# A change to a kernel

A Trainium2 kernel in raw Bass. Each change is traced through the code before it is run; then its result is given, and at the end why.

## The inputs

The reference program's inputs, by name, type and shape:

~~~text
L0_attn_hidden_states: float32 [2, 4096, 256]
L0_attn_Wq: float32 [256, 256]
L0_attn_Wk: float32 [256, 256]
L0_attn_Wv: float32 [256, 256]
L0_attn_Wo: float32 [256, 256]
L0_attn_norm_w: float32 [32]
L0_ffn_Wg: float32 [8, 256, 256]
L0_ffn_Wu: float32 [8, 256, 256]
L0_ffn_Wd: float32 [8, 256, 256]
L0_ffn_Wr: float32 [256, 8]
L0_ffn_temperature: float32 [1]
~~~

## The kernel

This version passes the check below. Parts that the changes do not touch are left out, as marked.

~~~python
import math
from contextlib import ExitStack
import concourse.bass as bass
from concourse import mybir
B, S, HID = 2, 4096, 256
H, D = 8, 32
E, INNER = 8, 256
P = 128
KT = HID // P
HG = H * D // P
HPG = H // HG
MT = INNER // P
ROWS = 256
BLOCKS = S // ROWS
TILES = B * ROWS // P
TOK = TILES * P
VA = D + 1
C = 64
PAIR = 2 * VA
LN_EPS = 1e-5
RMS_EPS = 1e-5
DENOM_EPS = 1.0
CENTER = 1.0 / math.e
LOWER = 0.5 - math.log(4.0 / 3.0)
UPPER = 0.5
TINY = 1e-8
STEPS = [
    [("xt", 0), ("xt", 1)],
    [("kv", 0)],
    [("q", 0), ("q", 1)],
    [("kt", 0)],
    [("su", 0), ("s", 0)],
    [("kv", 1), ("keep_x1",)],
    [("kt", 1)],
    [],
    [("o", 0), ("su", 1)],
    [("norm_stats", 0)],
    [("s", 1)],
    [("norm_apply", 0)],
    [("o", 1)],
    [("ot", 0), ("norm_stats", 1)],
    [("wo", 0)],
    [("norm_apply", 1), ("ln2_stats", 0)],
    [("ot", 1)],
    [("wo", 1), ("ln2_apply", 0)],
    [("ln2_add", 0), ("ln3_stats", 0)],
    [("ln2_stats", 1)],
    [("ln3_apply", 0)],
    [("ft", 0), ("ln2_apply", 1)],
    [("ln2_add", 1), ("ln3_stats", 1)],
    [],
    [("ln3_apply", 1)],
    [("ft", 1)],
    [("ft_out", 0), ("ft_out", 1)],
    [],
]
FIRST_STEPS = [
    [("xt", 0), ("xt", 1)],
    [("kv", 0), ("q", 0)],
    [("q", 1), ("kt", 0)],
    [("su", 0), ("s", 0)],
    [("kv", 1)],
    [("o", 0), ("kt", 1)],
    [("su", 1)],
    [("s", 1), ("norm_stats", 0)],
    [],
    [("o", 1), ("norm_apply", 0)],
    [("ot", 0), ("norm_stats", 1)],
    [("wo", 0)],
    [("norm_apply", 1), ("ln2_stats", 0)],
    [("ot", 1)],
    [("ln2_apply", 0)],
    [("wo", 1), ("ln2_add", 0), ("ln3_stats", 0)],
    [("ln2_stats", 1)],
    [("ln3_apply", 0), ("ln2_apply", 1)],
    [("ft", 0), ("ln2_add", 1), ("ln3_stats", 1)],
    [("ft_out", 0)],
    [("ln3_apply", 1)],
    [("ft", 1)],
    [("ft_out", 1)],
    [],
]
ROUTER = ("r",)
def psum_steps(steps):
    return [s for after in steps for s in after
            if s[0] in ("xt", "q", "kv", "kt", "s", "o", "su", "ot", "wo", "ft")] + [ROUTER]
PSUM_STEPS, FIRST_PSUM_STEPS = psum_steps(STEPS), psum_steps(FIRST_STEPS)
N_PSUM = len(PSUM_STEPS)
def build_program(nc, x, wq_t, wkv_t, wo_t, norm_w, wg, wu, wd, wr, temperature, out):
    f32, f32r = mybir.dt.float32, mybir.dt.float32r
    ALU, ACT, AX = mybir.AluOpType, mybir.ActivationFunctionType, mybir.AxisListType
    ctx = ExitStack()
    with ctx:
        def sb(name, shape, dt=f32):
            return ctx.enter_context(nc.sbuf_tensor(name, shape, dt))
        def sem(name):
            return ctx.enter_context(nc.semaphore(name))
        w_hi = sb("w_hi", [P, 3 * E, 2, 256], f32r)
        w_lo = sb("w_lo", [P, 3 * E, 2, 256], f32r)
        wq_hi, wq_lo = sb("wq_hi", [P, KT, HID], f32r), sb("wq_lo", [P, KT, HID], f32r)
        wkv_hi, wkv_lo = sb("wkv_hi", [P, KT, 2 * HID], f32r), sb("wkv_lo", [P, KT, 2 * HID], f32r)
# ... lines 102 to 107 left out
        half_inv_t = sb("half_inv_t", [P, 1])
        xs = sb("xs", [P, TILES, HID])
        rows = sb("rows", [P, TILES, HID])
        xt_hi, xt_lo = sb("xt_hi", [P, KT, TOK], f32r), sb("xt_lo", [P, KT, TOK], f32r)
        q_t = sb("q_t", [P, HG, TOK])
        k_sb = sb("k_sb", [P, TILES, H * D])
        v_sb = sb("v_sb", [P, TILES, H, VA])
        kz = sb("kz", [P, HG, 2, 2 * P])
        shared = sb("shared", [P, TILES * HID])
        prob = rows[:, :, :].rearrange("p t n -> p (t n)").rearrange("p (r b n c) -> p r b n c", r=2, b=2, c=C)
        o_n = shared[:, :].rearrange("p (a b h d) -> p a b h d", a=2, b=2, h=H)
        fin = shared[:, :].rearrange("p (t n) -> p t n", t=TILES)
        state = sb("state", [P, B, 4, 2, HG * PAIR])
        o_sb = sb("o_sb", [P, 2, H, VA])
        o_sq = sb("o_sq", [P, 2, H, VA])
        ot_hi, ot_lo = (xt[:, 0, :].rearrange("p (b n) -> p b n", b=B) for xt in (xt_hi, xt_lo))
        x1 = sb("x1", [P, TILES, HID])
        ft_hi, ft_lo = sb("ft_hi", [P, KT, TOK], f32r), sb("ft_lo", [P, KT, TOK], f32r)
        h_hi, h_lo = sb("h_hi", [P, 2, MT, TOK], f32r), sb("h_lo", [P, 2, MT, TOK], f32r)
        NSTAGE = 6
        late = sb("late", [P, NSTAGE * 512])
        h_f = late[:, 0:1024].rearrange("p (m n) -> p m n", m=MT)
        acc = late[:, 1024:2048].rearrange("p (t n) -> p t n", t=TILES)
        x1_kept = late[:, 2048:3072].rearrange("p (t n) -> p t n", t=TILES)
        bn1, bn2, bn3, bn4 = (sb(f"bn{n}", [P, TILES, 6]) for n in (1, 2, 3, 4))
        mv1, mv2, mv3, mv4 = (sb(f"mv{n}", [P, TILES, 2]) for n in (1, 2, 3, 4))
        var1, var2, var3, var4 = (sb(f"var{n}", [P, TILES]) for n in (1, 2, 3, 4))
        rstd1, rstd2, rstd3, rstd4 = (sb(f"rstd{n}", [P, TILES]) for n in (1, 2, 3, 4))
        shift1, shift2, shift3, shift4 = (sb(f"shift{n}", [P, TILES]) for n in (1, 2, 3, 4))
        den2, ssq = sb("den2", [P, 2, H]), sb("ssq", [P, 2, H])
        rms_in, rms_f = sb("rms_in", [P, 2, H]), sb("rms_f", [P, 2, 2, H])
        ident = sb("ident", [P, P])
        causal = sb("causal", [P, 1, C])
        odd_even = sb("odd_even", [P, 2])
        before = sb("before", [P, 1, E, E])
# ... lines 143 to 153 left out
        def bank(name):
            return ctx.enter_context(nc.psum_tensor(name, [P, 512], f32))
        gate_ps = bank("gate_ps")
        up_ps = [bank(f"up_ps{m}") for m in range(MT)]
        down_ps = bank("down_ps")
        att_ps = ctx.enter_context(nc.psum_tensor("att_ps", [P, 4, 512], f32))
        def counter(name, per_block, before_first=0):
            return sem(name), per_block, before_first
        x_loaded = counter("x_loaded", 32)
        out_stored = counter("out_stored", 32, 32)
        att_done = counter("att_done", N_PSUM)
        xn_ready = counter("xn_ready", 1)
        xt_hi_ready = counter("xt_hi_ready", KT)
        xt_ready = counter("xt_ready", KT)
        q_ready = counter("q_ready", HG)
        k_ready = counter("k_ready", 2)
        v_ready = counter("v_ready", 2)
        kz_ready = counter("kz_ready", 2)
        prob_ready = counter("prob_ready", 2)
        o_copied = counter("o_copied", 2)
        o_squared = counter("o_squared", 2)
        rms_in_ready = counter("rms_in_ready", 2)
        rms_ready = counter("rms_ready", 2)
        on_ready = counter("on_ready", 2)
        state_ready = counter("state_ready", 2)
        ot_hi_ready = counter("ot_hi_ready", 2)
# ... lines 180 to 203 left out
        down_done = counter("down_done", 2 * E)
        down_copied = counter("down_copied", 2)
        acc_scaled = counter("acc_scaled", 2)
        down_read = counter("down_read", 2 * (E - 1))
        out_ready = counter("out_ready", 2)
# ... lines 209 to 211 left out
        w_hi_ready = sem("w_hi_ready")
        w_ready = sem("w_ready")
# ... lines 214 to 219 left out
        dve_own, pool_own = sem("dve_own"), sem("pool_own")
        def reach(eng, count, block, k):
            s, per_block, first = count
            base, offset = block
            value = offset * per_block + k + first
            if isinstance(base, int):
                if base * per_block + value > first:
                    eng.wait_ge(s, base * per_block + value)
            else:
                eng.wait_ge(s, base * per_block + value)
        READ_OUT = {ROUTER: (rz_copied, 1)}
# ... lines 231 to 234 left out
        for p in range(2):
# ... lines 236 to 242 left out
            READ_OUT["ft", p] = (ft_ready, p + 1)
        def psum_order(a):
            return FIRST_PSUM_STEPS if isinstance(a[0], int) and a[0] + a[1] == 0 else PSUM_STEPS
        def number_of(step, a):
            return psum_order(a).index(step)
        def att_half(step, a):
            n = number_of(step, a) % 2
            columns = {"q": 512, "kv": 512, "s": 512, "su": B * HG * PAIR, "o": B * HPG * VA}.get(step[0], 256)
            return att_ps[:, 2 * n, :] if step[0] == "q" else att_ps[:, 2 * n:2 * n + 2, 0:columns]
        def is_last(f):
            return isinstance(f[0], int) and sum(f) == BLOCKS - 1
        def down_banks(f):
            return [down_ps[:, :]] + ([att_ps[:, n, :] for n in range(4)] if is_last(f) else [])
        def down_bank(e, p, f):
            banks = down_banks(f)
            return banks[(2 * e + p) % len(banks)]
        def down_is_read(eng, d, f):
            if d < 2:
                reach(eng, down_copied, f, d + 1)
            else:
                reach(eng, down_read, f, d - 1)
        UNITS = 3 * E
        def unit_src(u):
            return (wg, wu, wd)[u % 3][u // 3, :, :].rearrange("(k p) n -> p k n", p=P)
        def stage(u):
            n = (u + 4) % NSTAGE
            return n, late[:, 512 * n:512 * n + 512].rearrange("p (k n) -> p k n", k=2)
        wq_raw = late[:, 0:512].rearrange("p (k n) -> p k n", k=KT)
        wkv_raw = late[:, 512:1536].rearrange("p (k n) -> p k n", k=KT)
        wo_raw = late[:, 1536:2048].rearrange("p (k n) -> p k n", k=HG)
        ATT_W = 3
        def rows_of(dram, b, row):
            return dram[b, bass.ds(row, ROWS), :].rearrange("(c p) n -> p c n", p=P)
        def halves(ap):
            return ap.rearrange("p (a n) -> p a n", a=2)
        def tiles_of(tensor, b):
            return tensor[:, b:TILES:B, :]
        def out_add(engine, eng, p, f):
            ts = slice(2 * p, 2 * p + 2)
            reach(eng, x1_copied, f, 1)
            reach(eng, fin_ready, f, p + 1)
            engine.tensor_tensor(x1_kept[:, ts, :], x1_kept[:, ts, :], fin[:, ts, :], ALU.add).then_inc(out_ready[0], 1)
        block_scope = ctx.enter_context(nc.Block())
        @block_scope.sync
        def _(sp):
            def load_x(row):
                for b in range(B):
                    sp.dma_start(tiles_of(xs, b), rows_of(x, b, row)).then_inc(x_loaded[0], 16)
            def store_out(block, row):
                for p in range(2):
                    reach(sp, out_ready, block, p + 1)
                    sp.dma_start(out[:, bass.ds(row + p * P, P), :].rearrange("b p n -> p b n"),
                                 x1_kept[:, 2 * p:2 * p + 2, :]).then_inc(out_stored[0], 16)
            sp.sem_inc(out_stored[0], out_stored[2])
            load_x(0)
            sp.dma_start(wq_raw, wq_t.rearrange("(k p) n -> p k n", p=P)).then_inc(att_w_loaded[0], 16)
            sp.dma_start(wkv_raw, wkv_t.rearrange("(k p) n -> p k n", p=P)).then_inc(att_w_loaded[1], 16)
            sp.dma_start(nw[:, :], norm_w).then_inc(small_loaded, 16)
            sp.dma_start(wr_raw[:, :, :], wr.rearrange("(k p) n -> p k n", p=P)).then_inc(small_loaded, 16)
            sp.dma_start(temp[:, :], temperature.partition_broadcast(P)).then_inc(small_loaded, 16)
            sp.dma_start(wo_raw, wo_t.rearrange("(k p) n -> p k n", p=P)).then_inc(att_w_loaded[2], 16)
            for u in range(UNITS):
                n, slot = stage(u)
                if u >= 2:
                    sp.wait_ge(w_ready, {2: 1, 3: 2, 4: 2, 5: 3}.get(u, ATT_W + u - NSTAGE + 1))
                sp.dma_start(slot, unit_src(u)).then_inc(stage_loaded[n], 16)
            reach(sp, x1_ready, (0, 0), 2)
# ... lines 310 to 318 left out
        def _(pe):
            def products(dst, pairs, before_low=None):
                terms = [(lhs, r_hi) for lhs_parts, (r_hi, _) in pairs for lhs in lhs_parts]
                low_terms = [(l_hi, r_lo) for (l_hi, _), (_, r_lo) in pairs]
                for n, (lhs, rhs) in enumerate(terms + low_terms):
                    if n == len(terms) and before_low:
                        before_low()
                    last = nc.tensor.matmul(dst, lhs, rhs, start=n == 0, stop=n == len(terms + low_terms) - 1)
                return last
            def att_step(step, a):
                if step not in PSUM_STEPS:
                    return
                kind, dst, number = step[0], att_half(step, a), number_of(step, a)
                if number >= 2:
                    count, k = READ_OUT[psum_order(a)[number - 2]]
                    reach(pe, count, a, k)
                else:
                    count, k = READ_OUT[PSUM_STEPS[N_PSUM - 2 + (number + N_PSUM) % 2]]
                    reach(pe, count, (a[0], a[1] - 1), k)
                if kind == "xt":
                    k = step[1]
                    reach(pe, xn_ready, a, 1)
                    for t in range(TILES):
                        last = nc.tensor.transpose(dst[:, t // 2, t % 2 * P:t % 2 * P + P], rows[:, t, k * P:k * P + P],
                                                   ident[:, :])
                elif kind == "q":
                    g = step[1]
                    reach(pe, xt_ready, a, KT)
                    last = products(dst, [((wq_hi[:, k, g * P:g * P + P], wq_lo[:, k, g * P:g * P + P]),
                                           (xt_hi[:, k, :], xt_lo[:, k, :])) for k in range(KT)])
                elif kind == "kv":
                    p = step[1]
                    reach(pe, xt_ready, a, KT)
                    for b in range(B):
                        t = slice((2 * p + b) * P, (2 * p + b) * P + P)
                        last = products(dst[:, b, :], [((xt_hi[:, k, t], xt_lo[:, k, t]), (wkv_hi[:, k, :], wkv_lo[:, k, :]))
                                                       for k in range(KT)])
                elif kind == "kt":
# ... lines 357 to 377 left out
                elif kind == "o":
# ... lines 379 to 390 left out
                    for b in range(B):
                        for j in range(HPG):
                            for g in range(HG):
                                for i in range(2):
                                    chunk, c = slice(C * i, C * i + C), b * HPG * VA + j * VA
                                    last = nc.tensor.matmul(dst[C * g:C * g + C, i, c:c + VA],
                                                            prob[chunk, j // 2, b, 2 * g + j % 2, :],
                                                            v_sb[chunk, 2 * p + b, g * HPG + j, :],
                                                            start=False, stop=b == B - 1 and j == HPG - 1)
                elif kind == "su":
                    p = step[1]
                    reach(pe, v_ready, a, p + 1)
                    pe.sem_inc(quarters_begun, 1)
                    for b in range(B):
                        for g in range(HG):
                            for x in range(2):
                                for i in range(2):
                                    chunk, c, out_c = slice(C * i, C * i + C), g * P + 64 * x, (b * HG + g) * PAIR
                                    h = g * HPG + 2 * x
                                    last = nc.tensor.matmul(dst[64 * x:64 * x + 64, i, out_c:out_c + PAIR],
                                                            k_sb[chunk, 2 * p + b, c:c + 64], v_sb[chunk, 2 * p + b, h:h + 2, :],
                                                            start=True, stop=True)
                elif kind == "ot":
                    p = step[1]
                    reach(pe, on_ready, a, p + 1)
                    for b in range(B):
                        by_group = dst[:, b, :].rearrange("p (g i c) -> p i g c", g=HG, i=2)
# ... lines 418 to 440 left out
            def up(e, m, f):
                c = slice(m * P, m * P + P)
                def into(dst, n):
                    return products(dst[:, :], [((w_hi[:, 3 * e + n, k, c], w_lo[:, 3 * e + n, k, c]),
                                                 (ft_hi[:, k, :], ft_lo[:, k, :])) for k in range(KT)],
                                    before_low=lambda: reach(pe, ft_ready, f, 2))
                reach(pe, ft_hi_ready, f, 2)
                reach(pe, silu_ready, f, 2 * e + m)
                into(gate_ps, 0).then_inc(gate_done[0], 1)
                reach(pe, h_ready, f, 2 * e + m - 1)
                into(up_ps[m], 1).then_inc(up_done[0], 1)
            def down(e, p, f):
                reach(pe, h_lo_ready, f, 2 * e + 2)
                earlier = 2 * e + p - len(down_banks(f))
                if earlier >= 0:
                    down_is_read(pe, earlier, f)
                elif earlier == -len(down_banks(f)):
                    reach(pe, down_read, f, 0)
                else:
                    reach(pe, rz_copied, f, 1)
                dst = down_bank(e, p, f)
                for t in range(2):
                    c = slice((2 * p + t) * P, (2 * p + t) * P + P)
                    last = products(dst[:, t * HID:t * HID + HID],
                                    [((h_hi[:, e % 2, m, c], h_lo[:, e % 2, m, c]),
                                      (w_hi[:, 3 * e + 2, m, :], w_lo[:, 3 * e + 2, m, :])) for m in range(MT)])
                last.then_inc(down_done[0], 1)
            def attention(n, a):
                for step in STEPS[n]:
                    att_step(step, a)
            def first_expert(a, f):
                attention(0, a)
                for m in range(MT):
                    up(1, m, f)
                    if m > 0:
                        attention(2 * m, a)
                    down(0, m, f)
                    attention(2 * m + 1, a)
            def rest(a, f):
                for e in range(2, E):
                    for m in range(MT):
                        up(e, m, f)
                        attention(4 * e - 4 + 2 * m, a)
                        down(e - 1, m, f)
                        attention(4 * e - 3 + 2 * m, a)
                up(0, 0, a)
                att_step(ROUTER, a)
                down(E - 1, 0, f)
                up(0, 1, a)
                down(E - 1, 1, f)
            pe.wait_ge(const_ready, 1)
            for n, steps in enumerate(FIRST_STEPS):
                if n == 1:
                    pe.wait_ge(w_ready, ATT_W)
                for step in steps:
                    att_step(step, (0, 0))
            pe.wait_ge(w_ready, ATT_W + 3)
            up(0, 0, (0, 0))
            pe.wait_ge(wr_ready, 1)
            att_step(ROUTER, (0, 0))
            up(0, 1, (0, 0))
            pe.wait_ge(w_ready, ATT_W + UNITS)
            first_expert((1, 0), (0, 0))
            with nc.Fori(1, BLOCKS - 1, engines=bass.OrderedEngineSet([nc.tensor.engine]), hint_back_edge=True) as i:
                rest((i, 0), (i, -1))
                first_expert((i, 1), (i, 0))
            rest((BLOCKS - 1, 0), (BLOCKS - 2, 0))
            f = (BLOCKS - 1, 0)
            for e in range(1, E):
                up(e, 0, f)
# ... lines 511 to 519 left out
        def _(act):
            def copy(dst, src):
                return nc.scalar.activation(dst, src, ACT.Copy)
            def ln_apply(n, k, a, dst, src, tiles, shift, rstd):
                reach(act, rstd_ready[n - 1], a, k)
                for t in tiles:
                    last = nc.scalar.activation(dst[:, t, :], src[:, t, :], ACT.Identity, bias=shift[:, t:t + 1],
                                                scale=rstd[:, t:t + 1])
                return last
            def normalise_x(a):
                ln_apply(1, 1, a, rows, xs, range(TILES), shift1, rstd1).then_inc(xn_ready[0], 1)
            def normalise_out(p, f):
                ln_apply(4, p + 1, f, fin, fin, range(2 * p, 2 * p + 2), shift4, rstd4).then_inc(fin_ready[0], 1)
            def att_step(step, a):
                kind = step[0]
                if step in PSUM_STEPS and kind not in ("s", "su", "ft"):
                    reach(act, att_done, a, number_of(step, a) + 1)
                    src = att_half(step, a)
                if kind == "xt":
                    copy(halves(xt_hi[:, step[1], :]), src).then_inc(xt_hi_ready[0], 1)
                elif kind == "q":
                    copy(q_t[:, step[1], :], src).then_inc(q_ready[0], 1)
                elif kind == "kv":
                    ts = slice(2 * step[1], 2 * step[1] + 2)
                    copy(k_sb[:, ts, :], src[:, :, 0:HID]).then_inc(k_ready[0], 1)
                    copy(v_sb[:, ts, :, 0:D], src[:, :, HID:2 * HID].rearrange("p b (h d) -> p b h d", h=H))\
                        .then_inc(v_ready[0], 1)
                elif kind == "kt":
                    for j in range(2):
                        last = nc.scalar.activation(kz[:, :, j, :], src, ACT.Copy, scale=odd_even[:, j:j + 1])
                    last.then_inc(kz_ready[0], 1)
                elif kind == "o":
                    p = step[1]
                    reach(act, on_ready, a, p)
                    for i in range(2):
                        last = copy(o_sb[:, :, i * HPG:i * HPG + HPG, :],
                                    src[:, i, :].rearrange("p (b j v) -> p b j v", b=B, j=HPG))
                    last.then_inc(o_copied[0], 1)
                    reach(act, rms_in_ready, a, p)
                    reach(act, o_copied, a, p + 1)
                    nc.scalar.activation(o_sq[:, :, :, :], o_sb[:, :, :, :], ACT.Square).then_inc(o_squared[0], 1)
                elif kind == "ot":
                    copy(ot_hi, src).then_inc(ot_hi_ready[0], 1)
                elif kind == "wo":
                    p = step[1]
                    copy(rows[:, 2 * p:2 * p + 2, :], src)\
                        .then_inc(wo_copied[0], 1)
                elif kind == "ft_out":
                    p = step[1]
                    reach(act, att_done, a, number_of(("ft", p), a) + 1)
                    reach(act, up_done, a, 0)
                    copy(ft_hi[:, :, p * 2 * P:(p + 1) * 2 * P], att_half(("ft", p), a))\
                        .then_inc(ft_hi_ready[0], 1)
                elif kind == "ln2_apply":
                    p = step[1]
                    ln_apply(2, p + 1, a, rows, rows, range(2 * p, 2 * p + 2), shift2, rstd2).then_inc(ln2_applied[0], 1)
                elif kind == "ln3_apply":
                    p = step[1]
                    ln_apply(3, p + 1, a, rows, x1, range(2 * p, 2 * p + 2), shift3, rstd3).then_inc(x1n_ready[0], 1)
                elif kind == "r":
                    reach(act, logit_ready, a, 0)
                    copy(rz[:, :, :, :], src[:, 0, 0:TILES * 2 * E].rearrange("p (t a e) -> p t a e", t=TILES, a=2))\
                        .then_inc(rz_copied[0], 1)
            def router_tanh(a):
                reach(act, logit_ready, a, 1)
                reach(act, dist_ready, a, 0)
                nc.scalar.activation(tanh[:, :, :], logit[:, :, :], ACT.Tanh, scale=half_inv_t[:, 0:1])\
                    .then_inc(tanh_ready[0], 1)
            def keep_x1(f):
                reach(act, x1_ready, f, 2)
                reach(act, out_stored, f, 0)
                copy(x1_kept[:, :, :], x1[:, :, :]).then_inc(x1_copied[0], 1)
            def silu(e, m, f):
                reach(act, gate_done, f, 2 * e + m + 1)
                reach(act, h_lo_ready, f, 2 * e + m - 1)
                nc.scalar.activation(h_f[:, m, :], gate_ps[:, :], ACT.Silu).then_inc(silu_ready[0], 1)
            def copy_down(p, f):
                reach(act, down_read, f, 0)
                reach(act, down_done, f, p + 1)
                copy(acc[:, 2 * p:2 * p + 2, :], halves(down_bank(0, p, f))).then_inc(down_copied[0], 1)
            def high(e, m, f):
                reach(act, h_ready, f, 2 * e + m + 1)
                reach(act, down_done, f, 2 * e - 2)
                copy(h_hi[:, e % 2, m, :], h_f[:, m, :]).then_inc(h_hi_ready[0], 1)
            def attention(n, a, f=None):
                for step in STEPS[n]:
                    if step[0] == "keep_x1":
                        if f is not None:
                            keep_x1(f)
                    else:
                        att_step(step, a)
            def high_of_unit(u):
                n, raw = stage(u)
                act.wait_ge(stage_loaded[n], 16 * ((u // NSTAGE) + 1))
                copy(w_hi[:, u, :, :], raw).then_inc(w_hi_ready, 1)
            def first_expert(a, f, done):
                if a is not None:
                    attention(0, a, f)
                silu(1, 0, f)
                high(1, 0, f)
                copy_down(0, f)
                if a is not None:
                    attention(1, a, f)
                silu(1, 1, f)
                high(1, 1, f)
                if a is not None:
                    attention(2, a, f)
                if done is not None:
                    normalise_out(0, done)
                copy_down(1, f)
                if a is not None:
                    attention(3, a, f)
                if done is not None:
                    normalise_out(1, done)
            def rest(a, f, more=True):
                for e in range(2, E):
                    for m in range(MT):
                        silu(e, m, f)
                        attention(4 * e - 4 + 2 * m, a, f)
                        high(e, m, f)
                        attention(4 * e - 3 + 2 * m, a, f)
                silu(0, 0, a)
                att_step(ROUTER, a)
                high(0, 0, a)
                if more:
                    normalise_x((a[0], a[1] + 1))
                silu(0, 1, a)
                router_tanh(a)
                high(0, 1, a)
            act.wait_ge(att_w_loaded[0], 16)
            copy(wq_hi[:, :, :], wq_raw).then_inc(w_hi_ready, 1)
            act.wait_ge(att_w_loaded[1], 16)
            copy(wkv_hi[:, :, :], wkv_raw).then_inc(w_hi_ready, 1)
            normalise_x((0, 0))
            act.wait_ge(wo_scaled, 1)
            copy(wo_hi[:, :, :], wo_raw).then_inc(w_hi_ready, 1)
            act.wait_ge(small_loaded, 48)
            copy(wr_hl[:, :, 0:E], wr_raw[:, :, :])
            copy(wr_h0[:, :, 0:E], wr_raw[:, :, :])
            nc.scalar.activation(wr_h0[:, :, E:2 * E], wr_raw[:, :, :], ACT.Copy, scale=0.0).then_inc(wr_hi_ready, 1)
            for n, steps in enumerate(FIRST_STEPS):
                for step in steps:
                    att_step(step, (0, 0))
                high_of_unit(n)
            act.wait_ge(temp_ready, 1)
            act.wait_ge(w_ready, ATT_W + UNITS - 2)
            silu(0, 0, (0, 0))
            att_step(ROUTER, (0, 0))
            high(0, 0, (0, 0))
            router_tanh((0, 0))
            normalise_x((1, 0))
            silu(0, 1, (0, 0))
            high(0, 1, (0, 0))
            first_expert((1, 0), (0, 0), None)
            with act.Fori(1, BLOCKS - 1) as i:
                rest((i, 0), (i, -1))
                first_expert((i, 1), (i, 0), (i, -1))
            rest((BLOCKS - 1, 0), (BLOCKS - 2, 0), more=False)
            f = (BLOCKS - 1, 0)
            first_expert(None, f, (BLOCKS - 2, 0))
            keep_x1(f)
            for e in range(2, E):
                for m in range(MT):
                    silu(e, m, f)
                    high(e, m, f)
            normalise_out(0, f)
            normalise_out(1, f)
        @block_scope.vector
        def _(dve):
            def settle(ins):
                ins.then_inc(dve_own, 1)
                dve.wait_ge(dve_own, 1).then_inc(dve_own, -1)
            def low(dst, src, high_part):
                return nc.vector.tensor_tensor(dst, src, high_part.bitcast(f32), ALU.subtract)
            def ln_stats(n, src, tiles, bn, mv):
                for t in tiles:
                    last = nc.vector.bn_stats(bn[:, t, :], src[:, t, :])
                settle(last)
                for t in tiles:
                    last = nc.vector.bn_aggr(mv[:, t, :], bn[:, t, :])
                last.then_inc(moments_ready[n - 1][0], 1)
            def x_stats(a):
                reach(dve, x_loaded, a, 32)
                ln_stats(1, xs, range(TILES), bn1, mv1)
            def att_step(step, a):
                kind = step[0]
                if kind == "xt":
                    k = step[1]
                    reach(dve, xt_hi_ready, a, k + 1)
                    low(halves(xt_lo[:, k, :]), att_half(step, a), halves(xt_hi[:, k, :])).then_inc(xt_ready[0], 1)
                elif kind == "s":
                    reach(dve, att_done, a, number_of(step, a) + 1)
# ... lines 712 to 716 left out
                elif kind == "su":
# ... lines 718 to 729 left out
                    last.then_inc(state_ready[0], 1)
                elif kind == "norm_stats":
                    p = step[1]
                    reach(dve, o_squared, a, p + 1)
                    nc.vector.tensor_scalar(den2[:, :, :], o_sq[:, :, :, D], DENOM_EPS ** 2, RMS_EPS, ALU.max, ALU.mult)
                    settle(nc.vector.tensor_reduce(ssq[:, :, :], o_sq[:, :, :, 0:D], AX.X, ALU.add))
                    nc.vector.scalar_tensor_tensor(rms_in[:, :, :], ssq[:, :, :], 1.0 / D, den2[:, :, :], ALU.mult, ALU.add)\
                        .then_inc(rms_in_ready[0], 1)
                elif kind == "norm_apply":
                    p = step[1]
                    reach(dve, rms_ready, a, p + 1)
                    nc.vector.tensor_tensor(o_n[:, p, :, :, :], o_sb[:, :, :, 0:D],
                                            rms_f[:, p, :, :].unsqueeze(3).broadcast_to([P, B, H, D]), ALU.mult)\
                        .then_inc(on_ready[0], 1)
                elif kind == "ot":
                    p = step[1]
                    reach(dve, ot_hi_ready, a, p + 1)
                    low(ot_lo, att_half(step, a), ot_hi).then_inc(ot_ready[0], 1)
                elif kind == "ln2_stats":
                    p = step[1]
                    reach(dve, wo_copied, a, p + 1)
                    ln_stats(2, rows, range(2 * p, 2 * p + 2), bn2, mv2)
                elif kind == "ln2_add":
                    p = step[1]
                    ts = slice(2 * p, 2 * p + 2)
                    reach(dve, ln2_applied, a, p + 1)
                    reach(dve, x1_copied, a, 0)
                    nc.vector.tensor_tensor(x1[:, ts, :], rows[:, ts, :], xs[:, ts, :], ALU.add).then_inc(x1_ready[0], 1)
                elif kind == "ln3_stats":
                    p = step[1]
# ... lines 760 to 767 left out
            def hidden(e, m, f):
                reach(dve, silu_ready, f, 2 * e + m + 1)
                reach(dve, up_done, f, 2 * e + m + 1)
                nc.vector.tensor_tensor(h_f[:, m, :], h_f[:, m, :], up_ps[m][:, :], ALU.mult).then_inc(h_ready[0], 1)
            def low_hidden(e, m, f):
                reach(dve, h_hi_ready, f, 2 * e + m + 1)
                low(h_lo[:, e % 2, m, :], h_f[:, m, :], h_hi[:, e % 2, m, :]).then_inc(h_lo_ready[0], 1)
            def scale_first(p, f):
                reach(dve, route_ready, f, 1)
                reach(dve, down_copied, f, p + 1)
                for t in range(2 * p, 2 * p + 2):
                    last = nc.vector.tensor_scalar(acc[:, t, :], acc[:, t, :], route[:, t, 0:1], None, ALU.mult)
                last.then_inc(acc_scaled[0], 1)
            def add_down(e, p, f):
                if e == 1:
                    reach(dve, acc_scaled, f, p + 1)
                reach(dve, down_done, f, 2 * e + p + 1)
                for n in range(2):
                    t, src = 2 * p + n, down_bank(e, p, f)[:, n * HID:(n + 1) * HID]
                    dst = fin if e == E - 1 else acc
                    last = nc.vector.scalar_tensor_tensor(dst[:, t, :], src, route[:, t, e:e + 1], acc[:, t, :],
                                                          ALU.mult, ALU.add)
                last.then_inc(down_read[0], 1)
            def out_stats(p, f):
                reach(dve, down_read, f, 2 * (E - 2) + p + 1)
                ln_stats(4, fin, range(2 * p, 2 * p + 2), bn4, mv4)
            def route_rank(a):
                shape = [P, TILES, E, E]
                mine, other = (dist[:, :, :].unsqueeze(n).broadcast_to(shape) for n in (3, 2))
                reach(dve, dist_ready, a, 1)
                nc.vector.tensor_tensor(nearer[:, :, :, :], other, mine, ALU.is_lt)
                settle(nc.vector.tensor_tensor(as_near[:, :, :, :], other, mine, ALU.is_equal))
                settle(nc.vector.tensor_tensor(as_near[:, :, :, :], as_near[:, :, :, :],
                                               before[:, :, :, :].broadcast_to(shape), ALU.mult))
                settle(nc.vector.tensor_tensor(nearer[:, :, :, :], nearer[:, :, :, :], as_near[:, :, :, :], ALU.add))
                nc.vector.tensor_reduce(rank[:, :, :], nearer[:, :, :, :], AX.X, ALU.add).then_inc(rank_ready[0], 1)
# ... lines 804 to 821 left out
            def attention(n, a):
                for step in STEPS[n]:
                    att_step(step, a)
            LAG = 2
            def low_of_unit(u):
                dve.wait_ge(w_hi_ready, ATT_W + u + 1)
                low(w_lo[:, u, :, :], stage(u)[1], w_hi[:, u, :, :]).then_inc(w_ready, 1)
            x_stats((0, 0))
            nc.vector.memset(state[:, :, :, :, :], 0.0)
            settle(nc.vector.memset(v_sb[:, :, :, D:VA], 1.0))
            dve.wait_ge(small_loaded, 48)
            dve.wait_ge(att_w_loaded[2], 16)
            for g in range(HG):
                last = nc.vector.tensor_scalar(wo_raw[:, g, :], wo_raw[:, g, :], nw[:, g:g + 1], None, ALU.mult)
            last.then_inc(wo_scaled, 1)
            dve.wait_ge(w_hi_ready, 1)
            low(wq_lo[:, :, :], wq_raw, wq_hi[:, :, :]).then_inc(w_ready, 1)
            dve.wait_ge(w_hi_ready, 2)
            low(wkv_lo[:, :, :], wkv_raw, wkv_hi[:, :, :]).then_inc(w_ready, 1)
            dve.wait_ge(w_hi_ready, 3)
            low(wo_lo[:, :, :], wo_raw, wo_hi[:, :, :]).then_inc(w_ready, 1)
            dve.wait_ge(wr_hi_ready, 1)
            low(wr_hl[:, :, E:2 * E], wr_raw[:, :, :], wr_hl[:, :, 0:E]).then_inc(wr_ready, 1)
            settle(nc.vector.reciprocal(half_inv_t[:, :], temp[:, :]))
            nc.vector.tensor_scalar(half_inv_t[:, :], half_inv_t[:, :], 0.5, None, ALU.mult).then_inc(temp_ready, 1)
            dve.wait_ge(const_ready, 1)
            def first_expert(a, f, done):
                if a is not None:
                    attention(0, a)
                hidden(1, 0, f)
                low_hidden(1, 0, f)
                if done is not None:
                    out_stats(0, done)
                    out_stats(1, done)
                route_rank(f)
                if a is not None:
                    attention(1, a)
                hidden(1, 1, f)
                low_hidden(1, 1, f)
                if a is not None:
                    attention(2, a)
                route_weights(f)
                if a is not None:
                    attention(3, a)
                scale_first(0, f)
                scale_first(1, f)
                if done is not None:
                    reach(dve, out_ready, done, 2)
            def rest(a, f, more=True):
                for e in range(2, E):
                    for m in range(MT):
                        hidden(e, m, f)
                        attention(4 * e - 4 + 2 * m, a)
                        add_down(e - 1, m, f)
                        low_hidden(e, m, f)
                        attention(4 * e - 3 + 2 * m, a)
                if more:
                    x_stats((a[0], a[1] + 1))
                for m in range(MT):
                    hidden(0, m, a)
                    low_hidden(0, m, a)
                    add_down(E - 1, m, f)
            for n, steps in enumerate(FIRST_STEPS):
                for step in steps:
                    att_step(step, (0, 0))
                if n >= LAG:
                    low_of_unit(n - LAG)
            for u in range(len(FIRST_STEPS) - LAG, UNITS):
                low_of_unit(u)
            x_stats((1, 0))
            for m in range(MT):
                hidden(0, m, (0, 0))
                low_hidden(0, m, (0, 0))
            first_expert((1, 0), (0, 0), None)
            with dve.Fori(1, BLOCKS - 1) as i:
                rest((i, 0), (i, -1))
                first_expert((i, 1), (i, 0), (i, -1))
            rest((BLOCKS - 1, 0), (BLOCKS - 2, 0), more=False)
            f = (BLOCKS - 1, 0)
            first_expert(None, f, (BLOCKS - 2, 0))
            for e in range(2, E):
                for m in range(MT):
                    hidden(e, m, f)
                    low_hidden(e, m, f)
                    add_down(e - 1, m, f)
            for p in range(2):
                add_down(E - 1, p, f)
                out_stats(p, f)
            for p in range(2):
                out_add(nc.vector, dve, p, f)
        @block_scope.gpsimd
        def _(pool):
            def settle(ins):
                ins.then_inc(pool_own, 1)
                pool.wait_ge(pool_own, 1).then_inc(pool_own, -1)
            def inverse_root(n, k, tiles, a, mv, var, rstd, shift):
                reach(pool, moments_ready[n - 1], a, k)
                nc.gpsimd.tensor_tensor(shift[:, tiles], mv[:, tiles, 0], minus_one[:, tiles], ALU.mult)
                settle(nc.gpsimd.tensor_scalar(var[:, tiles], mv[:, tiles, 1], LN_EPS, None, ALU.add))
                settle(nc.gpsimd.tensor_tensor(rstd[:, tiles], var[:, tiles], minus_half[:, 0, tiles], ALU.pow))
                nc.gpsimd.tensor_tensor(shift[:, tiles], shift[:, tiles], rstd[:, tiles], ALU.mult)\
                    .then_inc(rstd_ready[n - 1][0], 1)
            def x_root(a):
                inverse_root(1, 1, slice(0, TILES), a, mv1, var1, rstd1, shift1)
            def out_root(f):
                for p in range(2):
                    inverse_root(4, p + 1, slice(2 * p, 2 * p + 2), f, mv4, var4, rstd4, shift4)
            def att_step(step, a):
                kind = step[0]
                if kind == "ln2_stats":
                    p = step[1]
                    inverse_root(2, p + 1, slice(2 * p, 2 * p + 2), a, mv2, var2, rstd2, shift2)
                elif kind == "ln3_stats":
                    p = step[1]
                    inverse_root(3, p + 1, slice(2 * p, 2 * p + 2), a, mv3, var3, rstd3, shift3)
                elif kind == "norm_stats":
                    p = step[1]
                    reach(pool, rms_in_ready, a, p + 1)
                    nc.gpsimd.tensor_tensor(rms_f[:, p, :, :], rms_in[:, :, :], minus_half[:, :, :], ALU.pow)\
                        .then_inc(rms_ready[0], 1)
            def router_logit(a):
                reach(pool, rz_copied, a, 1)
                nc.gpsimd.tensor_tensor(logit[:, :, :], rz[:, :, 0, :], rz[:, :, 1, :], ALU.add).then_inc(logit_ready[0], 1)
# ... lines 945 to 960 left out
            def attention(n, a):
                for step in STEPS[n]:
                    att_step(step, a)
# ... lines 964 to 1011 left out
def kernel(L0_attn_hidden_states, L0_attn_Wq, L0_attn_Wk, L0_attn_Wv, L0_attn_Wo, L0_attn_norm_w,
# ... lines 1013 to 1017 left out
    layouts = {
# ... lines 1019 to 1022 left out
        "norm_w": np.tile(L0_attn_norm_w, H).reshape(HG, P).T,
# ... lines 1024 to 1031 left out
    for name, a in layouts.items():
        a = np.ascontiguousarray(a)
        arrays[f"in_{name}"] = a
        args.append(nc.dram_tensor(f"in_{name}", a.shape, _mybir.dt.from_np(a.dtype), kind="ExternalInput").ap())
    args.append(nc.dram_tensor("out_rows", (B, S, HID), _mybir.dt.float32, kind="ExternalOutput").ap())
# ... lines 1037 to 1040 left out
~~~

## The check

Each version is built for the chip and then run in the instruction-level simulator with its race detector on. The run must end, and the outputs must be finite and agree with the reference within bounds. A version can fail by a data race, a semaphore race, a deadlock, NaN or inf, wrong values, a read of memory that it has not written, or a refusal by the build. The simulator fills memory that was never written with NaN and refuses most reads of bytes that still belong to an earlier tile. The race detector takes semaphore waits and drains, with what follows from them, as order. Queue order serves between TensorE's matmuls and transposes, except in the row-tile case below; on another engine it does not order a compute instruction's write after an earlier compute instruction's read, whatever the distance. It also counts as data races, when nothing orders them, two engines on one PSUM bank and 32-partition quadrant, reads included; two matmuls from different row tiles of one tiling mode into one bank and quadrant; and two Pool instructions in which different Q7 cores both read or both write the same 16 partitions, the cores being counted from each operand's start partition. A wait on an engine's compute instruction covers its earlier compute instructions. Most reads of SBUF or PSUM bytes last written under another tensor's name are refused, padding included.

## Change 1, to the kernel above

~~~diff
--- before.py
+++ after.py
@@ -28,22 +28,21 @@
     [("xt", 0), ("xt", 1)],
     [("kv", 0)],
     [("q", 0), ("q", 1)],
-    [("kt", 0)],
+    [("kv", 1), ("kt", 0)],
     [("su", 0), ("s", 0)],
-    [("kv", 1), ("keep_x1",)],
+    [("keep_x1",)],
     [("kt", 1)],
+    [("o", 0), ("su", 1)],
+    [("norm_stats", 0), ("s", 1)],
     [],
-    [("o", 0), ("su", 1)],
-    [("norm_stats", 0)],
-    [("s", 1)],
     [("norm_apply", 0)],
     [("o", 1)],
-    [("ot", 0), ("norm_stats", 1)],
+    [("ot", 0)],
+    [("norm_stats", 1)],
     [("wo", 0)],
     [("norm_apply", 1), ("ln2_stats", 0)],
-    [("ot", 1)],
-    [("wo", 1), ("ln2_apply", 0)],
-    [("ln2_add", 0), ("ln3_stats", 0)],
+    [("ot", 1), ("ln2_apply", 0)],
+    [("wo", 1), ("ln2_add", 0), ("ln3_stats", 0)],
     [("ln2_stats", 1)],
     [("ln3_apply", 0)],
     [("ft", 0), ("ln2_apply", 1)],
@@ -51,6 +50,7 @@
     [],
     [("ln3_apply", 1)],
     [("ft", 1)],
+    [],
     [("ft_out", 0), ("ft_out", 1)],
     [],
 ]
@@ -80,6 +80,8 @@
     [("ft_out", 1)],
     [],
 ]
+FIRST_WARM = {("kv", 0): 4, ("s", 0): 1, ("kv", 1): 2, ("s", 1): 3, ("o", 1): 4, ("ot", 0): 4, ("wo", 0): 5, ("ot", 1): 5,
+              ("wo", 1): 4, ("ft", 0): 10, ("ft", 1): 14}
 ROUTER = ("r",)
 def psum_steps(steps):
     return [s for after in steps for s in after
@@ -118,10 +120,12 @@
         o_n = shared[:, :].rearrange("p (a b h d) -> p a b h d", a=2, b=2, h=H)
         fin = shared[:, :].rearrange("p (t n) -> p t n", t=TILES)
         state = sb("state", [P, B, 4, 2, HG * PAIR])
-        o_sb = sb("o_sb", [P, 2, H, VA])
+        o_sb0 = sb("o_sb0", [P, 2, H, VA])
         o_sq = sb("o_sq", [P, 2, H, VA])
         ot_hi, ot_lo = (xt[:, 0, :].rearrange("p (b n) -> p b n", b=B) for xt in (xt_hi, xt_lo))
         x1 = sb("x1", [P, TILES, HID])
+        o_sb = [o_sb0[:, :, :, :], x1[:, :, :].rearrange("p t n -> p (t n)")[:, 0:2 * H * VA]
+                .rearrange("p (b h v) -> p b h v", b=2, h=H)]
         ft_hi, ft_lo = sb("ft_hi", [P, KT, TOK], f32r), sb("ft_lo", [P, KT, TOK], f32r)
         h_hi, h_lo = sb("h_hi", [P, 2, MT, TOK], f32r), sb("h_lo", [P, 2, MT, TOK], f32r)
         NSTAGE = 6
@@ -162,7 +166,7 @@
         x_loaded = counter("x_loaded", 32)
         out_stored = counter("out_stored", 32, 32)
         att_done = counter("att_done", N_PSUM)
-        xn_ready = counter("xn_ready", 1)
+        xn_ready = counter("xn_ready", TILES)
         xt_hi_ready = counter("xt_hi_ready", KT)
         xt_ready = counter("xt_ready", KT)
         q_ready = counter("q_ready", HG)
@@ -337,8 +341,11 @@
                     reach(pe, count, (a[0], a[1] - 1), k)
                 if kind == "xt":
                     k = step[1]
-                    reach(pe, xn_ready, a, 1)
                     for t in range(TILES):
+                        if psum_order(a) is FIRST_PSUM_STEPS:
+                            reach(pe, xn_ready, a, t + 1)
+                        elif t == 0:
+                            reach(pe, xn_ready, a, TILES)
                         last = nc.tensor.transpose(dst[:, t // 2, t % 2 * P:t % 2 * P + P], rows[:, t, k * P:k * P + P],
                                                    ident[:, :])
                 elif kind == "q":
@@ -399,7 +406,8 @@
                                                             start=False, stop=b == B - 1 and j == HPG - 1)
                 elif kind == "su":
                     p = step[1]
-                    reach(pe, v_ready, a, p + 1)
+                    if psum_order(a)[number - 2][0] != "kv":
+                        reach(pe, v_ready, a, p + 1)
                     pe.sem_inc(quarters_begun, 1)
                     for b in range(B):
                         for g in range(HG):
@@ -488,12 +496,20 @@
                 down(E - 1, 0, f)
                 up(0, 1, a)
                 down(E - 1, 1, f)
+            def warm(count):
+                for _ in range(count):
+                    nc.tensor.matmul(gate_ps[:, 0:P], ident[:, :], ident[:, :], start=True, stop=True)
             pe.wait_ge(const_ready, 1)
+            warm(14)
             for n, steps in enumerate(FIRST_STEPS):
-                if n == 1:
-                    pe.wait_ge(w_ready, ATT_W)
                 for step in steps:
+                    warm(FIRST_WARM.get(step, 0))
+                    if step == ("kv", 0):
+                        pe.wait_ge(w_ready, 2)
+                    if step == ("wo", 0):
+                        pe.wait_ge(w_ready, ATT_W)
                     att_step(step, (0, 0))
+            warm(2)
             pe.wait_ge(w_ready, ATT_W + 3)
             up(0, 0, (0, 0))
             pe.wait_ge(wr_ready, 1)
@@ -527,7 +543,8 @@
                                                 scale=rstd[:, t:t + 1])
                 return last
             def normalise_x(a):
-                ln_apply(1, 1, a, rows, xs, range(TILES), shift1, rstd1).then_inc(xn_ready[0], 1)
+                for t in range(TILES):
+                    ln_apply(1, 1, a, rows, xs, [t], shift1, rstd1).then_inc(xn_ready[0], 1)
             def normalise_out(p, f):
                 ln_apply(4, p + 1, f, fin, fin, range(2 * p, 2 * p + 2), shift4, rstd4).then_inc(fin_ready[0], 1)
             def att_step(step, a):
@@ -550,14 +567,14 @@
                     last.then_inc(kz_ready[0], 1)
                 elif kind == "o":
                     p = step[1]
-                    reach(act, on_ready, a, p)
+                    reach(act, on_ready, a, p - 1)
                     for i in range(2):
-                        last = copy(o_sb[:, :, i * HPG:i * HPG + HPG, :],
+                        last = copy(o_sb[p][:, :, i * HPG:i * HPG + HPG, :],
                                     src[:, i, :].rearrange("p (b j v) -> p b j v", b=B, j=HPG))
                     last.then_inc(o_copied[0], 1)
                     reach(act, rms_in_ready, a, p)
                     reach(act, o_copied, a, p + 1)
-                    nc.scalar.activation(o_sq[:, :, :, :], o_sb[:, :, :, :], ACT.Square).then_inc(o_squared[0], 1)
+                    nc.scalar.activation(o_sq[:, :, :, :], o_sb[p], ACT.Square).then_inc(o_squared[0], 1)
                 elif kind == "ot":
                     copy(ot_hi, src).then_inc(ot_hi_ready[0], 1)
                 elif kind == "wo":
@@ -648,9 +665,11 @@
                 high(0, 1, a)
             act.wait_ge(att_w_loaded[0], 16)
             copy(wq_hi[:, :, :], wq_raw).then_inc(w_hi_ready, 1)
+            normalise_x((0, 0))
             act.wait_ge(att_w_loaded[1], 16)
             copy(wkv_hi[:, :, :], wkv_raw).then_inc(w_hi_ready, 1)
-            normalise_x((0, 0))
+            for step in FIRST_STEPS[0]:
+                att_step(step, (0, 0))
             act.wait_ge(wo_scaled, 1)
             copy(wo_hi[:, :, :], wo_raw).then_inc(w_hi_ready, 1)
             act.wait_ge(small_loaded, 48)
@@ -658,8 +677,9 @@
             copy(wr_h0[:, :, 0:E], wr_raw[:, :, :])
             nc.scalar.activation(wr_h0[:, :, E:2 * E], wr_raw[:, :, :], ACT.Copy, scale=0.0).then_inc(wr_hi_ready, 1)
             for n, steps in enumerate(FIRST_STEPS):
-                for step in steps:
-                    att_step(step, (0, 0))
+                if n > 0:
+                    for step in steps:
+                        att_step(step, (0, 0))
                 high_of_unit(n)
             act.wait_ge(temp_ready, 1)
             act.wait_ge(w_ready, ATT_W + UNITS - 2)
@@ -676,12 +696,15 @@
                 first_expert((i, 1), (i, 0), (i, -1))
             rest((BLOCKS - 1, 0), (BLOCKS - 2, 0), more=False)
             f = (BLOCKS - 1, 0)
-            first_expert(None, f, (BLOCKS - 2, 0))
-            keep_x1(f)
+            first_expert(None, f, None)
             for e in range(2, E):
                 for m in range(MT):
                     silu(e, m, f)
                     high(e, m, f)
+                if e in (3, 4):
+                    normalise_out(e - 3, (BLOCKS - 2, 0))
+                if e == 6:
+                    keep_x1(f)
             normalise_out(0, f)
             normalise_out(1, f)
         @block_scope.vector
@@ -738,7 +761,7 @@
                 elif kind == "norm_apply":
                     p = step[1]
                     reach(dve, rms_ready, a, p + 1)
-                    nc.vector.tensor_tensor(o_n[:, p, :, :, :], o_sb[:, :, :, 0:D],
+                    nc.vector.tensor_tensor(o_n[:, p, :, :, :], o_sb[p][:, :, :, 0:D],
                                             rms_f[:, p, :, :].unsqueeze(3).broadcast_to([P, B, H, D]), ALU.mult)\
                         .then_inc(on_ready[0], 1)
                 elif kind == "ot":
@@ -781,6 +804,8 @@
             def add_down(e, p, f):
                 if e == 1:
                     reach(dve, acc_scaled, f, p + 1)
+                if e == E - 1 and is_last(f):
+                    reach(dve, down_read, f, 2 * (e - 2) + p + 1)
                 reach(dve, down_done, f, 2 * e + p + 1)
                 for n in range(2):
                     t, src = 2 * p + n, down_bank(e, p, f)[:, n * HID:(n + 1) * HID]
@@ -829,15 +854,17 @@
             x_stats((0, 0))
             nc.vector.memset(state[:, :, :, :, :], 0.0)
             settle(nc.vector.memset(v_sb[:, :, :, D:VA], 1.0))
+            dve.wait_ge(w_hi_ready, 1)
+            low(wq_lo[:, :, :], wq_raw, wq_hi[:, :, :]).then_inc(w_ready, 1)
+            dve.wait_ge(w_hi_ready, 2)
+            low(wkv_lo[:, :, :], wkv_raw, wkv_hi[:, :, :]).then_inc(w_ready, 1)
             dve.wait_ge(small_loaded, 48)
             dve.wait_ge(att_w_loaded[2], 16)
             for g in range(HG):
                 last = nc.vector.tensor_scalar(wo_raw[:, g, :], wo_raw[:, g, :], nw[:, g:g + 1], None, ALU.mult)
             last.then_inc(wo_scaled, 1)
-            dve.wait_ge(w_hi_ready, 1)
-            low(wq_lo[:, :, :], wq_raw, wq_hi[:, :, :]).then_inc(w_ready, 1)
-            dve.wait_ge(w_hi_ready, 2)
-            low(wkv_lo[:, :, :], wkv_raw, wkv_hi[:, :, :]).then_inc(w_ready, 1)
+            for step in FIRST_STEPS[0]:
+                att_step(step, (0, 0))
             dve.wait_ge(w_hi_ready, 3)
             low(wo_lo[:, :, :], wo_raw, wo_hi[:, :, :]).then_inc(w_ready, 1)
             dve.wait_ge(wr_hi_ready, 1)
@@ -865,7 +892,7 @@
                     attention(3, a)
                 scale_first(0, f)
                 scale_first(1, f)
-                if done is not None:
+                if a is not None and done is not None:
                     reach(dve, out_ready, done, 2)
             def rest(a, f, more=True):
                 for e in range(2, E):
@@ -882,8 +909,9 @@
                     low_hidden(0, m, a)
                     add_down(E - 1, m, f)
             for n, steps in enumerate(FIRST_STEPS):
-                for step in steps:
-                    att_step(step, (0, 0))
+                if n > 0:
+                    for step in steps:
+                        att_step(step, (0, 0))
                 if n >= LAG:
                     low_of_unit(n - LAG)
             for u in range(len(FIRST_STEPS) - LAG, UNITS):
@@ -903,7 +931,11 @@
                 for m in range(MT):
                     hidden(e, m, f)
                     low_hidden(e, m, f)
-                    add_down(e - 1, m, f)
+                    if e < E - 1:
+                        add_down(e - 1, m, f)
+            for p in range(2):
+                add_down(E - 2, p, f)
+            reach(dve, out_ready, (BLOCKS - 2, 0), 2)
             for p in range(2):
                 add_down(E - 1, p, f)
                 out_stats(p, f)
~~~

### Trace

1. Hunks in order.
- `STEPS`: `kv 1` moves to entry 3; `o 0`, `su 1` to 7; `norm_stats 0`, `s 1` to 8; later entries shift. att_ps halves.
- `FIRST_WARM`: new table.
- `o_sb` becomes a list: `o_sb0`, and a view of the first 528 floats of `x1`.
- `xn_ready` counts TILES = 4 per block; `normalise_x` increments per tile; PE `xt` waits follow.
- `su`: `v_ready` wait skipped behind a `kv`.
- `warm`: matmuls into gate_ps. `w_ready` waits split to 2 and 3.
- ACT `o`: `on_ready` k becomes p-1, with `o_sb[p]`.
- ACT and DVE prologues reordered, with first-block `xt` pulled forward.
- Last block: ACT `normalise_out` and `keep_x1` later; DVE `add_down(6)` deferred, new `down_read` and `out_ready` waits.

2. Table size. New STEPS: `ft_out` is entry 26 and the last `[]` is 27, so 28 entries. `rest` reaches 4*7-3+2 = 27. It fits. New PSUM order: xt0 0, xt1 1, kv0 2, q0 3, q1 4, kv1 5, kt0 6, su0 7, s0 8, kt1 9, o0 10, su1 11, s1 12, o1 13, ot0 14, wo0 15, ot1 16, wo1 17, ft0 18, ft1 19, r 20. N_PSUM stays 21. The wrap: number 0 takes index 19+1 = 20 (r, half 0), number 1 takes 19 (ft1, half 1). FIRST also ends ft1 19, r 20.

3. Can the new order deadlock? Each PE step waits for the read-out of number-2. kv1 waits q0 (entry 2). kt0 waits q1 and kv0's copy (entry 1). su0 waits kv1 (3), s0 waits kt0 (3), kt1 waits su0 (DVE, 4), o0 waits s0's prob (4), su1 waits kt1 (6), s1 waits o0's copy (ACT, 7), o1 waits su1 (7), ot0 waits s1 (8) and norm_apply 0 (10). ot1 in 16 needs norm_apply 1 (15), which needs norm_stats 1 (13). ln2_apply 0 on ACT is in 16 and ln2_add 0 on DVE in 17. ln2_stats 0 (15) needs ACT's wo 0 (14). Every dependency points to an earlier entry or earlier in the same one. In `rest`, PE, ACT and DVE place even entries after up/silu/hidden and odd ones after down/high/low_hidden, so no cycle arises with the experts there.

4. Reused buffers under the new order. kt1 rewrites kz after ACT sees att_done 10, past s0. s1 rewrites prob after att_done 13, past o0. kv1 rewrites v_sb and k_sb tiles 2 and 3 after this block's att_done 6, past the previous o1. ot1 rewrites ot_hi after att_done 17, past wo0, which had waited on DVE's low part. The relative order of su and o is unchanged, so the state slots see the same sequence. All close.

5. `su` without `v_ready`. Steady su0: number-2 = 5 is kv1, whose read-out wait must cover both copies. ACT issues k before v, so a v_ready of 2 covers all four tiles. The READ_OUT entry for kv is in left-out lines. Steady su1: number-2 = 9 is kt1, so it waits explicitly. FIRST: su0 sits behind q1 and su1 behind o0; both wait explicitly.

6. Does `o_sb[1]` in x1 destroy live data? 2*8*33 = 528 floats: tiles 0 and 1 and 16 floats of tile 2. ACT writes it at entry 11. The previous block's x1 readers are ln3_stats, ln3_apply and `keep_x1`, the last at entry 5 on ACT. Queue order alone does not cover a write after a read on ACT. However, kt1's copy (6) follows keep_x1 and increments kz_ready, PE s1 waits on that, and ACT's o1 waits att_done past s1. A wait covers earlier instructions, so it is ordered.

7. The other side: ln2_add 0 writes x1 tiles 0 and 1 while norm_apply 1 reads the view. Both are on DVE. norm_apply 1 precedes ln2_stats 0 in both tables; its moments_ready passes through Pool's rstd and ACT's ln2_applied 1, which ln2_add 0 waits on. ACT's Square read is covered through o_squared. The name read is x1, written under x1 by ACT's two copies, i = 0 and 1, covering all 8 heads. The reads cover only those 528 floats.

8. `o_sb0`: for block a, p = 0 waits on_ready 2a-1, which is norm_apply 0 of block a-1, the last reader. For p = 1, 2a covers norm_apply 1. Block 0 gives -1 and 0, both skipped. With register base i ≥ 1 the value is at least 1. o_sq keeps its rms_in_ready wait.

9. `xn_ready`: per block 4 increments, steady wait 4a+4, first block t+1 per tile. ACT increments in order. No other printed wait uses it.

10. Prologue. ACT: wq_hi, normalise_x, wkv_hi, xt copies, then waits wo_scaled. DVE: wq_lo, wkv_lo, scale wo, wo_scaled, xt low, then waits w_hi_ready 3. ACT's xt copies need PE transposes, which need const_ready and xn_ready only. DVE's xt low parts need xt_hi_ready, issued before ACT blocks. No cycle. w_ready still rises wq 1, wkv 2, wo 3, so SP's slot waits {2:1, 3:2, 4:2, 5:3} keep their meaning. PE waits 2 before kv0 (and thus q), 3 before wo0. Both later loops skip entry 0, so no step runs twice; 24 high_of_unit calls remain.

11. `warm`: ident is fp32 in SBUF, [128,128] on both sides, output 128 columns of gate_ps in one bank. It follows const_ready, as the transposes do. No engine reads gate_ps before gate_done of up(0,0), whose first product has start=True. Legal and ordered.

12. Last block, ACT. normalise_out of BLOCKS-2 runs after e = 3 and 4; keep_x1 after e = 6 waits out_stored, which needs Pool's out_add, which needs fin_ready issued earlier on ACT. DVE drops the out_ready wait in first_expert and waits before add_down(7,0), the first write into fin; that also guards bn4, mv4, rstd4 and shift4. Could Pool block in out_add before giving DVE something for this block's route? If so, scale_first and hidden(2,0) would stall, and ACT's high(2,0) could not reach e = 3. Pool's sequence and `route_weights` are left out; the printed lines show no such order.

13. Last block, DVE. add_down(1..5) run in the loop. add_down(6,0) reads acc written by add_down(5,0): hidden(7,0) follows it, ACT's high waits h_ready, and low_hidden waits h_hi_ready, so it is covered. add_down(7,p) waits down_read 11+p, exactly add_down(6,p). PE down indices 12 to 15 need reads of 7 to 10, that is down_read 6, 7, 8 and 9; the loop supplies 10. No cycle, and banks 12%5=2, 13%5=3, 14%5=4, 15%5=0 are free by those waits.

14. Weighing. No printed line yields a race, a cycle or a wrong value. The riskiest new access is ACT's write of `o_sb[1]` into x1, closed by the kz_ready to att_done chain after keep_x1, and on the far side by `reach(dve, ln2_applied, a, p + 1)`. The residual risk is the unseen Pool order in the last block, which would be a hang. The forecast is a pass.

Verdict before the run: it passes the check (chance of passing: 77 in 100).

### Result

The version passed the check. It also gave the right result on a Trainium2 chip.

## Why change 1 passed

A near version failed with a data race:

~~~text
RaceCondition: Single-core race (core 0)
READ(late) without proper synchronization with prior op WRITE(late) which is DVE instruction #2371, but this READ is only synchronized with DVE instructions through #2370.
Prior Instruction I-4439 : DVE TensorScalarPtr wait:S[down_done]>=253 out=[dt.float32@late_set+1024:[[3072, 128], [1, 256]]] in=[dt.float32@att_ps_set+512:[[2048, 128], [1, 256]], dt.float32@route_set+6:[[32, 128], [1, 1]], dt.float32@late_set+1024:[[3072, 128], [1, 256]]] op0=AluOpType.mult reverse0=False op1=AluOpType.add reverse1=False apply_transpose=False is_tensor_scalar_addr=False is_scalar_tensor_tensor=True is_tensor_tensor_scan=False negate_second_output=False 
[cut]
~~~

From that version to this one:

~~~diff
--- before.py
+++ after.py
@@ -407,5 +407,6 @@
                 elif kind == "su":
                     p = step[1]
-                    reach(pe, v_ready, a, p + 1)
+                    if psum_order(a)[number - 2][0] != "kv":
+                        reach(pe, v_ready, a, p + 1)
                     pe.sem_inc(quarters_begun, 1)
                     for b in range(B):
@@ -804,4 +805,6 @@
                 if e == 1:
                     reach(dve, acc_scaled, f, p + 1)
+                if e == E - 1 and is_last(f):
+                    reach(dve, down_read, f, 2 * (e - 2) + p + 1)
                 reach(dve, down_done, f, 2 * e + p + 1)
                 for n in range(2):
~~~

The easiest place to break was the tail of the last block. The change takes `add_down(6, m)` out of the loop and runs `add_down(E - 2, p, f)` just before `add_down(E - 1, p, f)`. The latter reads `acc`, which the former writes on the same engine. The line that orders them is `reach(dve, down_read, f, 2 * (e - 2) + p + 1)`: for e = 7 it waits for 11 + p, exactly the increment of `add_down(6, p)`.

The near version lacks that line. Its message names DVE #2371, waiting for `down_done` >= 253 = 15*16 + 13, with `route_set+6` and output `late_set+1024`: `add_down(6, 0)` of block 15 writing `acc` tile 0. The reader is cut off; it is likely `add_down(7, 0)`. Its `down_done` wait reaches back only to `add_down(4, 1)` through PE's own waits and to `low_hidden(7, 1)` through `h_lo_ready`, both before #2371. The older kernel was protected by `hidden`/`low_hidden` and by `out_stats` lying in between.

The deciding rule is in the check and the message: DVE queue order is not enough. The Trainium skill's VectorE page agrees that a read after write in two consecutive VectorE instructions is unsafe without a semaphore. The other difference, the `v_ready` test, does not touch `late`.

The trace in hindsight. The forecast was right. Step 13 decided it: it recounts the wait as 11 + p and ties it to `add_down(6,p)`, the line whose absence raced. Recounted: down indices 12 to 15 wait for `down_read` 6 to 9, the loop supplies 10, and the banks are 2, 3, 4 and 0. Step 14 ranked the x1 view as riskier than the `acc` read. Step 5 rested partly on the left-out `READ_OUT` entries, step 6 on a left-out `kz_ready` wait for `s`, and step 12 left the Pool sequence open. The pass settles that doubt about a hang in the simulator, and the chip run settles it for that run.

To carry over. When accumulation steps are regrouped so that a VectorE read of an accumulator directly follows its VectorE write, check that a semaphore wait reaches the count of that very write or of a later VectorE compute instruction, or that an explicit drain stands between, because the instructions that used to separate the two may have supplied the order.
